# A change to a kernel

A Trainium2 kernel in raw Bass. Each change is traced through the code before it is run; then its result is given, and at the end why.

## The inputs

From the reference program:

~~~python
kernel_name = 'mk_decoder_preln_d2_seqx_r8_a91ad9'
~~~

The reference program's inputs, by name, type and shape:

~~~text
x: float32 [4, 256, 256]
itok_BxS_13_99985: int32 [4, 256]
ctx_2048: float32 [4, 256, 256]
L0_attn_Wq: float32 [256, 256]
L0_attn_bq: float32 [256]
L0_attn_Wk: float32 [64, 256]
L0_attn_bk: float32 [64]
L0_attn_Wv: float32 [64, 256]
L0_attn_bv: float32 [64]
L0_attn_Wo: float32 [256, 256]
L0_attn_bo: float32 [256]
L0_ffn_gate_w: float32 [8, 256]
L0_ffn_w1: float32 [8, 256, 352]
L0_ffn_w2: float32 [8, 176, 256]
L0_ffn_sw1: float32 [176, 256]
L0_ffn_sw2: float32 [176, 256]
L0_ffn_sw3: float32 [256, 176]
L1_attn_in_proj_w: float32 [2112, 256]
L1_attn_conv1d_weight: float32 [1536, 1, 4]
L1_attn_conv1d_bias: float32 [1536]
L1_attn_z_bias: float32 [512]
L1_attn_D: float32 [64]
L1_attn_out_proj_w: float32 [256, 512]
L1_ffn_gate_weight: float32 [8, 256]
L1_ffn_gate_up_weights: float32 [8, 352, 256]
L1_ffn_down_weights: float32 [8, 256, 176]
L1_ffn_shared_gate_up: float32 [704, 256]
L1_ffn_shared_down: float32 [256, 352]
~~~

## The kernel

This version passes the check below. Parts that the changes do not touch are left out, as marked.

~~~python
from contextlib import ExitStack
import numpy as np
import concourse.bass as bass
from concourse import mybir
ALU = mybir.AluOpType
ACT = mybir.ActivationFunctionType
AX = mybir.AxisListType
F32 = mybir.dt.float32
BF16 = mybir.dt.bfloat16
I32 = mybir.dt.int32
U32 = mybir.dt.uint32
P = 128
B, L, D = 4, 256, 256
TOK = B * L
NT = L // P
KD = D // P
EPS = 1e-5
NH, HD = 16, 16
NKV = 4
QSCALE = HD ** -0.5
NEG = -1e30
SLOTS = 6
KQ = SLOTS * HD
VW = 32
VOCAB, E0 = 12500, 4
PER_EXPERT = VOCAB // E0
NE, FE = 8, 176
HALF = TOK // 2
TH = HALF // P
ROUTED = NE * FE // P
SHARED = {"C": 2, "F": 3}
EARLY = KD * (384 + D) + E0 * KD * D + E0 * TOK // 2
WCOLS = KD * 2 * P + D
DI, NS, NG, NV = 512, 64, 8, 64
PV = DI // NV
CONV = DI + 2 * NG * NS
CT = CONV // P
KS = 4
NB = 12
HG = 4
NHG = NV // HG
LAG = 2
RR = 3 + 3 * HG
RA = HG // 2 * 3 * NHG
def schedule(stages):
    steps = []
    after = {s: stages[i + 1] if i + 1 < len(stages) else None for i, s in enumerate(stages)}
    def norm(s, b):
        if after[s] is not None:
            steps.append(("ln", after[s], b))
    def turn(s, b):
        if s is not None and s != "E":
            steps.append(("lt", s, b))
# ... lines 54 to 57 left out
    for s in stages:
# ... lines 59 to 112 left out
        elif s in "CF":
# ... lines 114 to 125 left out
                    norm(s, b)
                    late.append((nxt, b))
        elif s == "D":
            while late:
                turn(*late.pop(0))
            steps.append(("dt_in", s, 0))
            for i in range(CT // 2):
                steps.append(("din", s, (0, i)))
                if i:
                    steps.append(("th", s, (0, i - 1)))
                    steps.append(("silu", s, (0, i - 1)))
                if i < 4:
                    steps.append((("dt", "acum", "at", "dz")[i], s, 0))
            steps.append(("th", s, (0, CT // 2 - 1)))
            steps.append(("silu", s, (0, CT // 2 - 1)))
            for kind in ("zs", "xt", "cb"):
                steps.append((kind, s, 0))
            units = B * NT
            for u in range(units + 1):
# ... lines 145 to 148 left out
                    beside[LAG + 1] = [("dy_t", s, u - 1)]
                    beside[LAG + 3] = [("dy", s, u - 1)]
                if u < units:
                    beside.setdefault(1, []).append(("state", s, u))
                if u < units and b + 1 < B:
                    for i in range(3):
                        for hg, kind in ((1, "din"), (3, "th"), (4, "silu")):
                            beside.setdefault(4 * i + hg, []).append((kind, s, (b + 1, 3 * c + i)))
                if u + 1 < units:
                    for hg, kind in ((6, "dz"), (10, "at"), (11, "zs"), (13, "xt"), (14, "cb")):
                        beside.setdefault(hg, []).append((kind, s, u + 1))
                for hg in range(NHG if u < units else LAG + 4):
                    if u < units:
                        steps.append(("ssd", s, (u, hg)))
                    elif hg == 0:
                        steps.append(("ssd_end", s, units))
# ... lines 165 to 173 left out
    at = {r: {} for r in "TVAOGWY"}
    def fill(ring, *key):
        at[ring][key] = len(at[ring])
    for kind, s, i in steps:
        if kind in ("lt", "m_t", "gate", "cw_t", "dt_in", "at", "dy_t"):
# ... lines 179 to 210 left out
        if kind in ("b_y", "moe_y"):
# ... lines 212 to 234 left out
def decoder(nc, A, out, stages="ABCDEF"):
    steps = schedule(stages)
    at = number(steps)
    with ExitStack() as ctx:
        def sb(name, shape, dt=F32):
            return ctx.enter_context(nc.sbuf_tensor("s_" + name, shape, dt))
        def ps(name):
            return ctx.enter_context(nc.psum_tensor(name, [P, 512], F32))
        def sem(name):
            return ctx.enter_context(nc.semaphore(name))
        bank = [ps(f"bank{i}") for i in range(8)]
        V = bank[0:2]
        AR = [bank[2], bank[3], bank[6]]
        O = bank[4:6]
        T = bank[7]
        G = bank[0:4]
        CW = bank[4]
        Y = bank[5:7]
# ... lines 253 to 261 left out
        identb = sb("identb", [P, P], BF16)
        masks = sb("masks", [P, 2 * P], BF16)
        maskt = sb("maskt", [P, P], BF16)
# ... lines 265 to 273 left out
        NW = 3
# ... lines 275 to 289 left out
        convw = sb("convw", [P, CT, KS + 1])
        zb = sb("zb", [P, DI])
        dskip = sb("dskip", [P, NV])
        tri = sb("tri", [P, 2, P])
        ARENA = 27200
        arena = sb("arena", [P, ARENA])
        at_ = [0]
        def cut(words, dt=F32, parts=P):
            a = arena[0:parts, at_[0]:at_[0] + words]
            at_[0] += words
            assert at_[0] <= ARENA, at_
            return a if dt is F32 else a.bitcast(dt)
        QT = cut(2 * NH * L // 2, BF16).rearrange("p (c h q) -> p c h q", c=2, h=NH)
        KT = cut(2 * NH * L // 2, BF16).rearrange("p (c h q) -> p c h q", c=2, h=NH)
# ... lines 304 to 309 left out
        MT = cut(L // 2, BF16, 2 * NH)
        NPT = 4
        PT = cut(NPT * 512).rearrange("p (c n) -> p c n", c=NPT)
# ... lines 313 to 320 left out
        NA = 3
# ... lines 322 to 326 left out
        NRAW = 2
        raw = cut(NRAW * 2 * (KS - 1 + L)).rearrange("p (c i t) -> p c i t", c=NRAW, i=2)
        xs = cut(2 * CT * L).rearrange("p (c i t) -> p c i t", c=2, i=CT)
        zt = cut(DI)
        zs = cut(2 * DI).rearrange("p (c n) -> p c n", c=2)
        NU = B * NT
# ... lines 333 to 335 left out
        AT = cut(2 * P // 2, BF16, RA).rearrange("p (i s) -> p i s", i=2)
        nAT = cut(2 * P // 2, BF16, RA).rearrange("p (i s) -> p i s", i=2)
        RS, RZ = NHG * HG * P // 2, NHG * P // 2
        rows_s = [a.rearrange("p (j g s) -> p j g s", j=HG, g=NHG)
                  for a in (cut(RS, BF16, RR), early[0:RR, 0:RS].bitcast(BF16))]
        rows_z = [a.rearrange("p (g z) -> p g z", g=NHG)
                  for a in (cut(RZ, BF16, RR), early[0:RR, RS:RS + RZ].bitcast(BF16))]
        XS = NHG * P
# ... lines 344 to 348 left out
        XD = cut(DI)
        Du = cut(2 * DI).rearrange("p (c n) -> p c n", c=2)
        CBs = cut(2 * NG * P).rearrange("p (c g s) -> p c g s", c=2, g=NG)
        NM = 4
        M = cut(NM * 512).rearrange("p (c n) -> p c n", c=NM)
        stt = cut(NG // 2 * NS).rearrange("p (g n) -> p g n", g=NG // 2)
# ... lines 355 to 358 left out
        t_max, t_rest = yf, yo
        def sems(names):
            return [sem(n) for n in names.split()]
        x_in, const_in, attn_in, ctx_in, tok_in, gate_in, mix_in, hot_in = sems(
# ... lines 363 to 366 left out
        t_full, t_read, v_full, v_read, a_full, a_read, o_read = sems(
            "t_full t_read v_full v_read a_full a_read o_read")
# ... lines 369 to 371 left out
            "qk_ready v_copied parts_ready q_stacked stack_ready")
        mp_ready, m_landed, pv_used, attn_added = sems(
            "mp_ready m_landed pv_used attn_added")
        mask_ready, xm_ready, hb_ready, hm_ready, s_ready = sems("mask_ready xm_ready hb_ready hm_ready s_ready")
        gsub_ready, gexp_ready, cwp_ready = sems("gsub_ready gexp_ready cwp_ready")
        raw_cleared, conv_done, tanh_ready, xs_ready = sems("raw_cleared conv_done tanh_ready xs_ready")
        z_tanh = sem("z_tanh")
        zs_ready, nab_ready, u_ready, w_ready, ln_ready, dt_ready = sems(
            "zs_ready nab_ready u_ready w_ready ln_ready dt_ready")
        ap_ready, decin_ready, dec_ready, rows_landed = sems("ap_ready decin_ready dec_ready rows_landed")
        xsp_ready = sem("xsp_ready")
        du_ready, xd_ready, m_ready, m_used, yf_ready = sems("du_ready xd_ready m_ready m_used yf_ready")
        first = {s: i for i, s in enumerate(stages)}
        turned = [s for s in stages if s != "E"]
        attns = [s for s in stages if s in "AE"]
        def ln_index(s, b):
            return first[s] * B + b
        def attn_index(s, b):
            return attns.index(s) * B + b
        def xn_of(s, b):
            if s == "E":
                k = sum(t < s for t in turned) % 2
                return xnT[:, k].rearrange("p k t -> p (k t)").rearrange("p (n d) -> p n d", d=D)[:, NT * b:NT * b + NT, :]
            return xn[:, ln_index(s, b) % 2]
        def xnT_of(s):
            return xnT[:, turned.index(s) % 2]
        def added(s, b):
            if s in "AE":
                return attn_added, attn_index(s, b) + 1
            if s in "BCF":
                return y_read, at["Y"][s, b] + 1
            return v_read, at["V"]["dy", s, NT * b + 1] + 1
        def previous(s):
            return added(stages[first[s] - 1], B - 1)
        def ssd_on_pool(hg):
            return hg % 4 == 3
        out_v = out.rearrange("b (t p) d -> p (b t) d", p=P)
        x_v = A["x"].rearrange("b (t p) d -> p (b t) d", p=P)
        ctx_v = A["ctx"].rearrange("b (t p) d -> p (b t) d", p=P)
        def row(name, n):
            return A[name].rearrange("(a n) -> a n", a=1).to_broadcast([P, n])
        block = ctx.enter_context(nc.Block())
        m_pool = sem("m_pool")
        def g_other(s):
            return sum(k[0] == "b_h" for k in at["G"])
        def decayed(eng, e, s, i, mine):
            u, hg = i
            if ssd_on_pool(hg) != mine:
                return
            k = NHG * u + hg
            if hg < 4:
                eng.wait_ge(v_read, at["V"]["cb", s, u, 1] + 1)
            eng.wait_ge(a_read, at["A"]["ssd", s, u, hg] + 1)
            m = M[:, k % NM, :].rearrange("p (h z) -> p h z", h=HG)
            e.tensor_tensor(m, m, CBs[:, u % 2, hg // (NV // NG):NG:NG // HG, :],
                            ALU.mult).then_inc(m_sem(hg), 1)
        def m_sem(hg):
            return m_pool if ssd_on_pool(hg) else m_ready
        def m_value(u, hg):
            mine = [ssd_on_pool(q) == ssd_on_pool(hg) for q in range(NHG)]
            return u * sum(mine) + sum(mine[:hg + 1])
        def moe_half(s, hf):
            return 2 * (s == "F" and "C" in first) + hf
        def stage_of(ring, key):
            return key[0] if ring == "Y" else key[1]
        def w_all(s):
            return 2 * (SHARED[s] + ROUTED)
        def stack_end(k, t):
            s = attns[k // B]
            return at["A"]["stack_t", s, k % B, t, 2 if s == "A" else 3]
        @block.sync
        def _(sp):
# ... lines 444 to 457 left out
            sp.dma_start(wout[:, :, :], A["wout"]).then_inc(mix_in, 16)
            sp.dma_start(convw[:, :, :], A["convw"]).then_inc(mix_in, 16)
            sp.dma_start(zb[:, :], row("zb", DI)).then_inc(mix_in, 16)
            sp.dma_start(dskip[:, :], row("dskip", NV)).then_inc(mix_in, 16)
            sp.dma_start(tri[:, :, :], A["tri"]).then_inc(mix_in, 16)
            for kind, s, i in steps:
                if kind == "m_t":
# ... lines 465 to 504 left out
        def _(pool):
            g = nc.gpsimd
            own = [0]
            def link(ins):
                own[0] += 1
                ins.then_inc(pl, 1)
                pool.wait_ge(pl, own[0])
            link(g.memset(mhalf[:, :], -0.5))
            for kind, s, i in steps:
# ... lines 514 to 554 left out
                elif kind == "switch" and s == "D":
                    if first[s]:
                        pool.wait_ge(*previous(s))
                    for a in xsp:
                        g.memset(a, 0.0)
                    g.memset(raw[:, :, :, 0:KS - 1], 0.0).then_inc(raw_cleared, 1)
                    pool.wait_ge(raw_cleared, 1)
                elif kind == "dt":
                    pool.wait_ge(t_read, at["T"]["dt_in", s, i] + 1)
                    link(g.tensor_scalar(t_max, t_a, 0.0, None, ALU.max))
                    link(g.tensor_tensor(t_abs, t_max, t_max, ALU.add))
                    g.tensor_tensor(t_abs, t_abs, t_a, ALU.subtract).then_inc(nab_ready, 1)
                    pool.wait_ge(u_ready, 1)
                    g.tensor_scalar(t_1u, t_u, 1.0, None, ALU.add).then_inc(w_ready, 1)
                    pool.wait_ge(w_ready, 1)
                    link(g.tensor_scalar(t_rest, t_1u, -1.0, None, ALU.add))
                    g.tensor_tensor(t_u, t_u, t_rest, ALU.subtract).then_inc(w_ready, 1)
                elif kind == "xt":
                    c = i % 2
                    pool.wait_ge(a_read, at["A"]["xt", s, i, 0] + 1)
                    pool.wait_ge(dt_ready, 1)
                    if i >= 2:
                        pool.wait_ge(yf_ready, i - 1)
                    if i >= 2:
                        pool.wait_ge(m_used, NHG * (i - 1))
                    x5 = Xt[:, c, :].rearrange("p (j g q w) -> p g j q w", j=HG, g=HG, w=PV)
                    for h in range(HG):
                        ins = g.tensor_copy(xsp[c][:, :, h, :, h, :], x5[:, :, :, h, :])
                    ins.then_inc(xsp_ready, 1)
                    g.tensor_tensor(Du[:, c, :].rearrange("p (h w) -> p h w", w=PV),
                                    Xt[:, c, :].rearrange("p (h w) -> p h w", w=PV),
                                    ddt[:, i * NV:(i + 1) * NV].unsqueeze(2).to_broadcast([P, NV, PV]), ALU.mult).then_inc(du_ready, 1)
                    if c == 0:
                        pool.wait_ge(dec_ready, 1)
                        if i:
                            pool.wait_ge(t_full, at["T"]["state", s, i - 2] + 1)
                        g.tensor_tensor(XD.rearrange("p (h w) -> p h w", w=PV),
                                        Xt[:, c, :].rearrange("p (h w) -> p h w", w=PV),
                                        dec[:, i * NV:(i + 1) * NV].unsqueeze(2).to_broadcast([P, NV, PV]), ALU.mult).then_inc(xd_ready, 1)
                elif kind == "ssd":
                    decayed(pool, g, s, i, True)
        @block.scalar
        def _(act):
            a = nc.scalar
            own = [0]
            def link(ins):
                own[0] += 1
                ins.then_inc(ac, 1)
                act.wait_ge(ac, own[0])
            def start(s):
                if first[s]:
                    act.wait_ge(*previous(s))
            for kind, s, i in steps:
# ... lines 608 to 613 left out
                elif kind == "stack_t":
# ... lines 615 to 617 left out
                    for t in range(NT):
                        for j in range(3 if s == "A" else 4):
                            n = at["A"]["stack_t", s, i, t, j]
                            act.wait_ge(a_full, n + 1)
                            heads = 4 if j == 2 and s == "A" else 8
                            src = AR[n % 3][:, :].bitcast(BF16)[0:KQ, 0:heads * P].rearrange("p (h q) -> p h q", h=heads)
                            to = QT if j < 2 else KT
                            h0 = 8 * (j % 2)
                            a.copy(to[0:KQ, k % 2, h0:h0 + heads, t * P:(t + 1) * P], src).then_inc(a_read, 1)
                elif kind == "m_t":
                    k = attn_index(s, i)
# ... lines 629 to 647 left out
                elif kind == "o_t" and s == "A":
                    act.wait_ge(t_full, at["T"]["o_t", s, i] + 1)
                    if i:
                        act.wait_ge(v_full, at["V"]["o", s, i - 1] + 1)
                    a.copy(yT[:, :, :], T[:, :].rearrange("p (k q) -> p k q", k=KD)).then_inc(t_read, 1)
                elif kind == "b_h":
                    for f in range(KD):
# ... lines 655 to 659 left out
                elif kind == "gate":
                    act.wait_ge(t_full, at["T"]["gate", s, i] + 1)
                    h = 2 * (s == "F" and "C" in first) + i
                    if h:
                        act.wait_ge(cwp_ready, h)
                    a.copy(lg[:, :, :], T[:, 0:TH * NE].rearrange("p (t e) -> p t e", t=TH)).then_inc(t_read, 1)
                    act.wait_ge(gsub_ready, h + 1)
                    a.activation(g2[:, :, :], g1[:, :, :], ACT.Exp).then_inc(gexp_ready, 1)
                elif kind == "cw_t":
                    act.wait_ge(t_full, at["T"]["cw_t", s, i] + 1)
                    m = [v for (kk, ss, hh, jj), v in at["W"].items() if (ss, hh) < (s, i)]
                    if m:
                        act.wait_ge(cw_full, max(m) + 1)
                    a.copy(cwT[:, :], T[:, :].bitcast(BF16)[0:3 * NE, 0:HALF]).then_inc(t_read, 1)
                elif kind == "moe" and i[1] < SHARED[s] + ROUTED:
                    n = at["G"]["moe", s, i[0], i[1]]
# ... lines 676 to 679 left out
                elif kind == "din":
                    b, j = i
                    m = b * (CT // 2) + j
                    n = at["A"]["din", s, b, j]
                    act.wait_ge(a_full, n + 1)
                    if m >= NRAW:
                        act.wait_ge(xs_ready, m - NRAW + 1)
                    a.copy(raw[:, m % NRAW, :, KS - 1:], AR[n % 3][:, :].rearrange("p (i t) -> p i t", i=2)
                           ).then_inc(a_read, 1)
                elif kind == "th":
                    b, j = i
                    m = b * (CT // 2) + j
                    act.wait_ge(conv_done, KS * (m + 1))
                    a.activation(raw[:, m % NRAW, :, KS - 1:], xs[:, b % 2, 2 * j:2 * j + 2, :], ACT.Tanh
                                 ).then_inc(tanh_ready, 1)
                elif kind == "dt_in":
                    act.wait_ge(t_full, at["T"]["dt_in", s, i] + 1)
                    a.copy(t_a, T[:, :]).then_inc(t_read, 1)
                elif kind == "zs":
                    act.wait_ge(v_read, at["V"]["dz", s, i] + 1)
                    if i >= 2:
                        act.wait_ge(yf_ready, i - 1)
                    a.activation(zs[:, i % 2, :], zt[:, :], ACT.Tanh).then_inc(z_tanh, 1)
                elif kind == "dt":
                    act.wait_ge(nab_ready, 1)
                    a.activation(t_u, t_abs, ACT.Exp, scale=-1.0).then_inc(u_ready, 1)
                    act.wait_ge(w_ready, 1)
                    a.activation(t_abs, t_1u, ACT.Ln).then_inc(ln_ready, 1)
                elif kind == "acum":
                    for k, t in ((0, t_a), (1, t_u)):
                        act.wait_ge(t_full, at["T"]["acum", s, k] + 1)
                        a.copy(t, T[:, :]).then_inc(t_read, 1)
                    act.wait_ge(decin_ready, 1)
                    a.activation(dec, dec, ACT.Exp).then_inc(dec_ready, 1)
                elif kind == "at":
# ... lines 715 to 718 left out
                    a.copy(AT[:, :, :], src)
                    a.activation(nAT[:, :, :], src, ACT.Copy, scale=-1.0).then_inc(t_read, 1)
                elif kind == "xt":
                    n = at["A"]["xt", s, i, 0]
                    act.wait_ge(a_full, n + 1)
                    if i >= 2:
                        act.wait_ge(xsp_ready, i - 1)
                        act.wait_ge(du_ready, i - 1)
                        act.wait_ge(xd_ready, (i - 2) // 2 + 1)
                    a.copy(Xt[:, i % 2, :], AR[n % 3][:, :]).then_inc(a_read, 1)
                    if i % 2 == 0:
                        n = at["A"]["xt", s, i, 1]
# ... lines 731 to 747 left out
                elif kind == "y_t" and s == "D":
                    act.wait_ge(m_used, NHG * (i + 1))
                    if i:
                        act.wait_ge(v_full, at["V"]["dy", s, i - 1] + 1)
                    a.copy(ys, O[at["O"]["ssd", s, i] % 2][:, :]).then_inc(o_read, 1)
                elif kind == "dy_t":
                    act.wait_ge(t_full, at["T"]["dy_t", s, i] + 1)
                    if i:
                        act.wait_ge(v_full, at["V"]["dy", s, i - 1] + 1)
                    a.copy(yfT[:, :, :], T[:, :].rearrange("p (k q) -> p k q", k=DI // P)).then_inc(t_read, 1)
        @block.tensor
        def _(pe):
            mm = nc.tensor.matmul
            tr = nc.tensor.transpose
            def t_bank(*key):
                if at["T"][key]:
                    pe.wait_ge(t_read, at["T"][key])
                return T
            def v_bank(*key):
                n = at["V"][key]
                if n >= 2:
                    pe.wait_ge(v_read, n - 1)
                return V[n % 2]
            def a_bank(*key):
                n = at["A"][key]
                if n >= 3:
                    pe.wait_ge(a_read, n - 2)
                return AR[n % 3]
            def o_bank(*key):
                n = at["O"][key]
                if n >= 2:
                    pe.wait_ge(o_read, n - 1)
                return O[n % 2]
            def scan(s, u, hg):
                k = NHG * u + hg
                if hg == 0:
                    bk = o_bank("ssd", s, u)
                    pe.wait_ge(xsp_ready, u + 1)
                pe.wait_ge(m_sem(hg), m_value(u, hg))
                bk = O[at["O"]["ssd", s, u] % 2]
                quarter, h = divmod(hg, HG)
                for j in range(HG):
                    ins = mm(bk[j * 32:(j + 1) * 32, quarter * P:(quarter + 1) * P],
                             xsp[u % 2][:, quarter, h, j, :, :].rearrange("p q w -> p (q w)"),
                             M[:, k % NM, j * P:(j + 1) * P], start=(h == 0), stop=(h == HG - 1), skip_group_check=True)
                ins.then_inc(m_used, 1)
            pe.wait_ge(const_in, 64)
            for kind, s, i in steps:
# ... lines 796 to 1035 left out
                elif kind == "dz":
                    bk = v_bank("dz", s, i)
                    for k in range(KD):
                        ins = mm(bk[:, :], xnT_of(s)[:, k, i * P:(i + 1) * P], win[:, k, CONV:CONV + DI],
                                 start=(k == 0), stop=(k == KD - 1))
                    ins.then_inc(v_full, 1)
                elif kind == "dt_in":
                    bk = t_bank("dt_in", s, i)
# ... lines 1044 to 1049 left out
                elif kind == "acum":
                    pe.wait_ge(dt_ready, 1)
                    for k in range(2):
                        bk = t_bank("acum", s, k)
                        mm(bk[:, :], tri[:, k, :], t_max, start=True, stop=True).then_inc(t_full, 1)
                elif kind == "at":
                    bk = t_bank("at", s, i)
# ... lines 1057 to 1061 left out
                elif kind == "xt":
                    b, c = divmod(i, NT)
                    pe.wait_ge(xs_ready, (CT // 2) * (b + 1))
                    for part in range(2 if c == 0 else 1):
                        bk = a_bank("xt", s, i, part)
                        for k in range(4):
                            ins = tr(bk[:, k * P:(k + 1) * P], xs[:, b % 2, 4 * part + k, c * P:(c + 1) * P], ident[:, :])
                        ins.then_inc(a_full, 1)
                elif kind == "cb":
                    b, c = divmod(i, NT)
                    for par in range(2):
                        bk = v_bank("cb", s, i, par)
                        rows = slice(NS * par, NS * par + NS)
                        for g2_ in range(NG // 2):
                            ins = mm(bk[:, g2_ * P:(g2_ + 1) * P], xs[rows, b % 2, 4 + g2_, c * P:(c + 1) * P],
                                     xs[rows, b % 2, 8 + g2_, c * P:(c + 1) * P], start=True, stop=True)
                        ins.then_inc(v_full, 1)
                elif kind == "ssd":
                    u, hg = i
                    if hg == 0:
                        pe.wait_ge(rows_landed, 16 * 6 * (u + 1))
                    bk = a_bank("ssd", s, u, hg)
                    mm(bk[:, :], identb[:, :], maskt[:, :].unsqueeze(1).to_broadcast([P, HG, P]),
                       start=True, stop=False, skip_group_check=True)
                    mm(bk[:, :], rows_z[u % 2][:, hg, :], rows_s[u % 2][:, :, hg, :], start=False, stop=True,
                       skip_group_check=True).then_inc(a_full, 1)
                    k = NHG * u + hg - LAG
                    if k >= 0:
                        scan(s, *divmod(k, NHG))
                elif kind == "ssd_end":
                    for k in range(NHG * i - LAG, NHG * i):
                        scan(s, *divmod(k, NHG))
                elif kind == "state" and i % 2 == 0:
                    bk = t_bank("state", s, i)
                    pe.wait_ge(xd_ready, i // 2 + 1)
                    pe.wait_ge(a_read, at["A"]["xt", s, i, 1] + 1)
                    for g_ in range(NG):
                        lo = NS * (g_ % 2)
                        ins = mm(bk[lo:lo + NS, (g_ // 2) * NS:(g_ // 2 + 1) * NS], Bt[:, g_ * NS:(g_ + 1) * NS],
                                 XD[:, g_ * NS:(g_ + 1) * NS], start=True, stop=True)
                    ins.then_inc(t_full, 1)
                elif kind == "state":
                    b = i // NT
                    pe.wait_ge(t_read, at["T"]["state", s, i - 1] + 1)
                    for par in range(2):
                        bk = v_bank("state", s, i, par)
                        rows = slice(NS * par, NS * par + NS)
                        for g2_ in range(NG // 2):
                            ins = mm(bk[:, g2_ * NS:(g2_ + 1) * NS], xs[rows, b % 2, 8 + g2_, P:L], stt[rows, g2_, :],
                                     start=True, stop=True)
                        ins.then_inc(v_full, 1)
                elif kind == "dy_t":
                    bk = t_bank("dy_t", s, i)
                    pe.wait_ge(yf_ready, i + 1)
                    for k in range(DI // P):
                        ins = tr(bk[:, k * P:(k + 1) * P], yf[:, k * P:(k + 1) * P], ident[:, :])
                    ins.then_inc(t_full, 1)
                elif kind == "dy":
                    bk = v_bank("dy", s, i)
                    pe.wait_ge(t_read, at["T"]["dy_t", s, i] + 1)
                    for k in range(DI // P):
                        ins = mm(bk[:, 0:D], yfT[:, k, :], wout[:, k, :], start=(k == 0), stop=(k == DI // P - 1))
                    ins.then_inc(v_full, 1)
        @block.vector
        def _(dve):
            v = nc.vector
            own = [0]
            def link(ins):
                own[0] += 1
                ins.then_inc(dv, 1)
                dve.wait_ge(dv, own[0])
            dve.wait_ge(x_in, 64)
            for kind, s, i in steps:
                if kind == "ln":
# ... lines 1136 to 1141 left out
                    for t in range(NT):
                        link(v.bn_aggr(mv[:, c, t, :], stats[:, c, t, :]))
                    v.tensor_scalar(ve[:, c, :], mv[:, c, :, 1], EPS, None, ALU.add).then_inc(ve_ready, 1)
                    dve.wait_ge(rstd_ready, n + 1)
                    if s != "E":
# ... lines 1147 to 1299 left out
                elif kind == "moe" and i[1] < SHARED[s] + ROUTED:
# ... lines 1301 to 1305 left out
                    if w >= NA:
                        dve.wait_ge(w_used, w - NA + 1)
                    v.tensor_tensor(act_[:, w % NA, :], G[2 * (n % 2) + 1][:, :], sg[:, n % 2, :], ALU.mult).then_inc(g_read, 1)
                    if j >= SHARED[s]:
                        m = at["W"]["moe", s, hf, j]
                        dve.wait_ge(cw_full, m + 1)
                        dve.wait_ge(g_read, n + 1)
                        v.tensor_tensor(act_[:, w % NA, :], act_[:, w % NA, :], CW[:, :], ALU.mult).then_inc(cw_read, 1)
                elif kind == "switch" and s == "D":
                    dve.wait_ge(mix_in, 96)
                    dve.wait_ge(raw_cleared, 1)
                    link(v.tensor_scalar(convw[:, :, :], convw[:, :, :], 0.5, None, ALU.mult))
                    link(v.tensor_scalar(zb[:, :], zb[:, :], 0.5, None, ALU.mult))
                elif kind == "din":
                    b, j = i
                    m = b * (CT // 2) + j
                    dve.wait_ge(a_read, at["A"]["din", s, b, j] + 1)
                    if b >= 2:
                        dve.wait_ge(v_read, at["V"]["state", s, NT * (b - 2) + 1, 1] + 1)
                    for k in range(KS):
                        for h in range(2):
                            ct = 2 * j + h
                            o = xs[:, b % 2, ct, :]
                            w = convw[:, ct, KS - 1 - k:KS - k]
                            src = raw[:, m % NRAW, h, KS - 1 - k:KS - 1 - k + L]
                            if k == 0:
                                ins = v.tensor_scalar(o, src, w, convw[:, ct, KS:KS + 1], ALU.mult, ALU.add)
                            else:
                                ins = v.scalar_tensor_tensor(o, src, w, o, ALU.mult, ALU.add)
                        ins.then_inc(conv_done, 1)
                        if k < KS - 1:
                            dve.wait_ge(conv_done, KS * m + k + 1)
                elif kind == "silu":
                    b, j = i
                    m = b * (CT // 2) + j
                    dve.wait_ge(tanh_ready, m + 1)
                    half = xs[:, b % 2, 2 * j:2 * j + 2, :]
                    v.scalar_tensor_tensor(half, raw[:, m % NRAW, :, KS - 1:], 1.0, half, ALU.add, ALU.mult
                                           ).then_inc(xs_ready, 1)
                elif kind == "dz":
                    n = at["V"]["dz", s, i]
                    dve.wait_ge(v_full, n + 1)
                    v.scalar_tensor_tensor(zt[:, :], V[n % 2][:, :], 0.5, zb[:, :], ALU.mult, ALU.add).then_inc(v_read, 1)
                elif kind == "zs":
                    dve.wait_ge(z_tanh, i + 1)
                    v.scalar_tensor_tensor(zs[:, i % 2, :], zs[:, i % 2, :], 1.0, zt[:, :], ALU.add, ALU.mult
                                           ).then_inc(zs_ready, 1)
                elif kind == "dt":
# ... lines 1354 to 1360 left out
                    v.tensor_tensor(ddt.rearrange("p (u h) -> p u h", h=NV), ddt.rearrange("p (u h) -> p u h", h=NV),
                                    dskip[:, :].unsqueeze(1).to_broadcast([P, NU, NV]), ALU.mult).then_inc(dt_ready, 1)
                elif kind == "acum":
                    dve.wait_ge(t_read, at["T"]["acum", s, 1] + 1)
                    cum, last, d3 = (a.rearrange("p (b c h) -> p b c h", c=NT, h=NV) for a in (t_a, t_u, dec))
                    v.tensor_tensor(d3[:, :, 0], last[:, :, 0], cum[:, :, 0], ALU.subtract)
                    v.tensor_copy(d3[:, :, 1], cum[:, :, 1]).then_inc(decin_ready, 1)
                    cum, rest = (a.rearrange("p (u j g) -> p u j g", j=HG, g=NHG) for a in (t_a, t_rest))
                    link(v.tensor_copy(ap_[:, :, :, 0, :], cum))
                    link(v.tensor_tensor(rest, cum, ap_[:, :, :, 0, :], ALU.subtract))
                    link(v.tensor_copy(ap_[:, :, :, 1, :], rest))
                    v.tensor_tensor(ap_[:, :, :, 2, :], rest, ap_[:, :, :, 1, :], ALU.subtract).then_inc(ap_ready, 1)
                elif kind == "cb":
                    if i >= 2:
                        dve.wait_ge(m_pool, m_value(i - 2, NHG - 1))
                    for par in range(2):
                        n = at["V"]["cb", s, i, par]
                        dve.wait_ge(v_full, n + 1)
                        v.tensor_copy(CBs[:, i % 2, par:NG:2, :], V[n % 2][:, :].rearrange("p (g s) -> p g s", g=NG // 2)
                                      ).then_inc(v_read, 1)
                elif kind == "ssd":
                    decayed(dve, v, s, i, False)
                elif kind == "state" and i % 2 == 1:
                    dve.wait_ge(dec_ready, 1)
                    for par in range(2):
                        n = at["V"]["state", s, i, par]
                        dve.wait_ge(v_full, n + 1)
                        o4 = yo.rearrange("p (g j h w) -> p g j h w", g=NG // 2, j=2, w=PV)[:, :, par]
                        e4 = dec[:, i * NV:(i + 1) * NV].rearrange("p (g j h) -> p g j h", g=NG // 2, j=2)[:, :, par]
                        for g_ in range(NG // 2):
                            ins = v.tensor_tensor(o4[:, g_], V[n % 2][:, g_ * NS:(g_ + 1) * NS].rearrange("p (h w) -> p h w", w=PV),
                                                  e4[:, g_].unsqueeze(2).to_broadcast([P, NG, PV]), ALU.mult)
                        ins.then_inc(v_read, 1)
                elif kind == "y_t":
                    b, c = divmod(i, NT)
                    n = at["V"]["y_t", s, i]
                    dve.wait_ge(v_full, n + 1)
                    dve.wait_ge(du_ready, i + 1)
                    dve.wait_ge(zs_ready, i + 1)
                    if i:
                        dve.wait_ge(t_full, at["T"]["dy_t", s, i - 1] + 1)
                    def quarters(a):
                        return a.rearrange("p (j g f) -> p g j f", j=HG, g=HG)
                    v.tensor_tensor(quarters(yf), V[n % 2][:, :].rearrange("p (g j f) -> p g j f", g=HG, j=HG),
                                    quarters(Du[:, c, :]), ALU.add).then_inc(v_read, 1)
                    dve.wait_ge(v_read, n + 1)
                    if c:
                        dve.wait_ge(v_read, at["V"]["state", s, i, 1] + 1)
                        link(v.tensor_tensor(yf, yf, yo, ALU.add))
                    v.tensor_tensor(yf, yf, zs[:, c, :], ALU.mult).then_inc(yf_ready, 1)
                elif kind == "dy":
                    n = at["V"]["dy", s, i]
                    dve.wait_ge(v_full, n + 1)
                    v.tensor_tensor(x[:, i, :], x[:, i, :], V[n % 2][:, 0:D], ALU.add).then_inc(v_read, 1)
def layouts(inp):
    bf = np.dtype("bfloat16")
    f = {k: np.asarray(v) for k, v in inp.items()}
    def rows(w):
        return np.ascontiguousarray(w.reshape(-1, P, w.shape[1]).transpose(1, 0, 2))
# ... lines 1420 to 1433 left out
    def tiles(gate, up, down, n):
        pad = n * P - gate.shape[1]
        gate, up = (np.pad(w, ((0, 0), (0, pad))).reshape(KD, P, n, P) for w in (gate, up))
        down = np.pad(down, ((0, pad), (0, 0))).reshape(n, P, D)
        gu = np.stack([gate, up], 3).transpose(2, 1, 0, 3, 4).reshape(n, P, 2 * KD * P)
        return np.concatenate([gu, down], 2)
    def cat(w):
        return w.transpose(1, 0, 2).reshape(D, NE * FE)
# ... lines 1442 to 1459 left out
    turn = np.tile(np.cos(theta) + np.sin(theta), (1, 2)).astype(np.float32)
    arrays["rope"] = np.ascontiguousarray(np.concatenate([np.tile(turn * np.float32(QSCALE), (1, NH)), np.tile(turn, (1, NKV))],
                                                         1).reshape(NT, P, -1).transpose(1, 0, 2))
    expert = (np.arange(ROUTED * P) // FE).reshape(ROUTED, P)
    arrays["sel"] = np.tile(expert[None] == np.arange(NE)[:, None, None], (3, 1, 1)).astype(bf)
    arrays["iota"] = np.tile(np.arange(NE, dtype=np.float32), (P, 1))
    arrays["tri"] = np.stack([-(i[:, None] <= i[None, :]).astype(np.float32), -np.ones((P, P), np.float32)], 1)
    arrays["onehot"] = np.tile(np.repeat(np.eye(HG), 3, 0)[:, :, None, None], (1, 1, NHG, P)).astype(bf)
    arrays["ones3"] = np.ones((3, NHG, P)).astype(bf)
    return arrays
def kernel(**inputs):
    import concourse.bacc as bacc
    from concourse.bass_utils import run_bass_kernel_spmd
    nc = bacc.Bacc("TRN2", target_bir_lowering=False, num_devices=1)
    arrays = layouts(inputs)
    args = {n: nc.dram_tensor(f"in_{n}", a.shape, mybir.dt.from_np(a.dtype), kind="ExternalInput").ap()
            for n, a in arrays.items()}
    out = nc.dram_tensor("out_x", (B, L, D), F32, kind="ExternalOutput").ap()
    decoder(nc, args, out)
    r = run_bass_kernel_spmd(nc, [{f"in_{n}": a for n, a in arrays.items()}], core_ids=[0])
    return r.results[0]["out_x"]
~~~

## The check

Each version is built for the chip and then run in the instruction-level simulator with its race detector on. The run must end, and the outputs must be finite and agree with the reference within bounds. A version can fail by a data race, a semaphore race, a deadlock, NaN or inf, wrong values, a read of memory that it has not written, or a refusal by the build. The simulator fills memory that was never written with NaN and refuses most reads of bytes that still belong to an earlier tile.

## Change 1, to the kernel above

~~~diff
--- before.py
+++ after.py
@@ -39,7 +39,7 @@
 NB = 12
 HG = 4
 NHG = NV // HG
-LAG = 2
+LAG = 3
 RR = 3 + 3 * HG
 RA = HG // 2 * 3 * NHG
 def schedule(stages):
@@ -129,13 +129,16 @@
             while late:
                 turn(*late.pop(0))
             steps.append(("dt_in", s, 0))
+            steps.append(("dt", s, 0))
             for i in range(CT // 2):
                 steps.append(("din", s, (0, i)))
                 if i:
                     steps.append(("th", s, (0, i - 1)))
                     steps.append(("silu", s, (0, i - 1)))
-                if i < 4:
-                    steps.append((("dt", "acum", "at", "dz")[i], s, 0))
+                for k in range(1, KS):
+                    steps.append(("tap", s, (0, i, k)))
+                if i in (1, 2, 3):
+                    steps.append((("acum", "at", "dz")[i - 1], s, 0))
             steps.append(("th", s, (0, CT // 2 - 1)))
             steps.append(("silu", s, (0, CT // 2 - 1)))
             for kind in ("zs", "xt", "cb"):
@@ -152,10 +155,14 @@
                     beside.setdefault(1, []).append(("state", s, u))
                 if u < units and b + 1 < B:
                     for i in range(3):
-                        for hg, kind in ((1, "din"), (3, "th"), (4, "silu")):
-                            beside.setdefault(4 * i + hg, []).append((kind, s, (b + 1, 3 * c + i)))
+                        pair = (b + 1, 3 * c + i)
+                        beside.setdefault(3 * i, []).append(("din", s, pair))
+                        for k in range(1, KS):
+                            beside.setdefault(3 * i + k, []).append(("tap", s, (*pair, k)))
+                        beside.setdefault(3 * i + 4, []).append(("th", s, pair))
+                        beside.setdefault(3 * i + 5, []).append(("silu", s, pair))
                 if u + 1 < units:
-                    for hg, kind in ((6, "dz"), (10, "at"), (11, "zs"), (13, "xt"), (14, "cb")):
+                    for hg, kind in ((7, "dz"), (9, "at"), (10, "zs"), (12, "xt"), (13, "cb")):
                         beside.setdefault(hg, []).append((kind, s, u + 1))
                 for hg in range(NHG if u < units else LAG + 4):
                     if u < units:
@@ -375,7 +382,7 @@
         mask_ready, xm_ready, hb_ready, hm_ready, s_ready = sems("mask_ready xm_ready hb_ready hm_ready s_ready")
         gsub_ready, gexp_ready, cwp_ready = sems("gsub_ready gexp_ready cwp_ready")
         raw_cleared, conv_done, tanh_ready, xs_ready = sems("raw_cleared conv_done tanh_ready xs_ready")
-        z_tanh = sem("z_tanh")
+        z_tanh, halved = sems("z_tanh halved")
         zs_ready, nab_ready, u_ready, w_ready, ln_ready, dt_ready = sems(
             "zs_ready nab_ready u_ready w_ready ln_ready dt_ready")
         ap_ready, decin_ready, dec_ready, rows_landed = sems("ap_ready decin_ready dec_ready rows_landed")
@@ -403,33 +410,14 @@
             return v_read, at["V"]["dy", s, NT * b + 1] + 1
         def previous(s):
             return added(stages[first[s] - 1], B - 1)
-        def ssd_on_pool(hg):
-            return hg % 4 == 3
         out_v = out.rearrange("b (t p) d -> p (b t) d", p=P)
         x_v = A["x"].rearrange("b (t p) d -> p (b t) d", p=P)
         ctx_v = A["ctx"].rearrange("b (t p) d -> p (b t) d", p=P)
         def row(name, n):
             return A[name].rearrange("(a n) -> a n", a=1).to_broadcast([P, n])
         block = ctx.enter_context(nc.Block())
-        m_pool = sem("m_pool")
         def g_other(s):
             return sum(k[0] == "b_h" for k in at["G"])
-        def decayed(eng, e, s, i, mine):
-            u, hg = i
-            if ssd_on_pool(hg) != mine:
-                return
-            k = NHG * u + hg
-            if hg < 4:
-                eng.wait_ge(v_read, at["V"]["cb", s, u, 1] + 1)
-            eng.wait_ge(a_read, at["A"]["ssd", s, u, hg] + 1)
-            m = M[:, k % NM, :].rearrange("p (h z) -> p h z", h=HG)
-            e.tensor_tensor(m, m, CBs[:, u % 2, hg // (NV // NG):NG:NG // HG, :],
-                            ALU.mult).then_inc(m_sem(hg), 1)
-        def m_sem(hg):
-            return m_pool if ssd_on_pool(hg) else m_ready
-        def m_value(u, hg):
-            mine = [ssd_on_pool(q) == ssd_on_pool(hg) for q in range(NHG)]
-            return u * sum(mine) + sum(mine[:hg + 1])
         def moe_half(s, hf):
             return 2 * (s == "F" and "C" in first) + hf
         def stage_of(ring, key):
@@ -591,8 +579,6 @@
                         g.tensor_tensor(XD.rearrange("p (h w) -> p h w", w=PV),
                                         Xt[:, c, :].rearrange("p (h w) -> p h w", w=PV),
                                         dec[:, i * NV:(i + 1) * NV].unsqueeze(2).to_broadcast([P, NV, PV]), ALU.mult).then_inc(xd_ready, 1)
-                elif kind == "ssd":
-                    decayed(pool, g, s, i, True)
         @block.scalar
         def _(act):
             a = nc.scalar
@@ -684,12 +670,19 @@
                     act.wait_ge(a_full, n + 1)
                     if m >= NRAW:
                         act.wait_ge(xs_ready, m - NRAW + 1)
-                    a.copy(raw[:, m % NRAW, :, KS - 1:], AR[n % 3][:, :].rearrange("p (i t) -> p i t", i=2)
-                           ).then_inc(a_read, 1)
+                    act.wait_ge(halved, 1)
+                    if b >= 2:
+                        act.wait_ge(v_read, at["V"]["state", s, NT * (b - 2) + 1, 1] + 1)
+                    pair = AR[n % 3][:, :].rearrange("p (i t) -> p i t", i=2)
+                    for h in range(2):
+                        ct = 2 * j + h
+                        a.activation(xs[:, b % 2, ct, :], pair[:, h, :], ACT.Identity,
+                                     bias=convw[:, ct, KS:KS + 1], scale=convw[:, ct, KS - 1:KS])
+                    a.copy(raw[:, m % NRAW, :, KS - 1:], pair).then_inc(a_read, 1)
                 elif kind == "th":
                     b, j = i
                     m = b * (CT // 2) + j
-                    act.wait_ge(conv_done, KS * (m + 1))
+                    act.wait_ge(conv_done, (KS - 1) * (m + 1))
                     a.activation(raw[:, m % NRAW, :, KS - 1:], xs[:, b % 2, 2 * j:2 * j + 2, :], ACT.Tanh
                                  ).then_inc(tanh_ready, 1)
                 elif kind == "dt_in":
@@ -783,7 +776,7 @@
                 if hg == 0:
                     bk = o_bank("ssd", s, u)
                     pe.wait_ge(xsp_ready, u + 1)
-                pe.wait_ge(m_sem(hg), m_value(u, hg))
+                pe.wait_ge(m_ready, k + 1)
                 bk = O[at["O"]["ssd", s, u] % 2]
                 quarter, h = divmod(hg, HG)
                 for j in range(HG):
@@ -1069,22 +1062,21 @@
                         ins.then_inc(a_full, 1)
                 elif kind == "cb":
                     b, c = divmod(i, NT)
-                    for par in range(2):
-                        bk = v_bank("cb", s, i, par)
-                        rows = slice(NS * par, NS * par + NS)
-                        for g2_ in range(NG // 2):
-                            ins = mm(bk[:, g2_ * P:(g2_ + 1) * P], xs[rows, b % 2, 4 + g2_, c * P:(c + 1) * P],
+                    banks = [v_bank("cb", s, i, par) for par in range(2)]
+                    for g2_ in range(NG // 2):
+                        for par in range(2):
+                            rows = slice(NS * par, NS * par + NS)
+                            ins = mm(banks[par][:, g2_ * P:(g2_ + 1) * P], xs[rows, b % 2, 4 + g2_, c * P:(c + 1) * P],
                                      xs[rows, b % 2, 8 + g2_, c * P:(c + 1) * P], start=True, stop=True)
-                        ins.then_inc(v_full, 1)
+                            if g2_ == NG // 2 - 1:
+                                ins.then_inc(v_full, 1)
                 elif kind == "ssd":
                     u, hg = i
                     if hg == 0:
                         pe.wait_ge(rows_landed, 16 * 6 * (u + 1))
                     bk = a_bank("ssd", s, u, hg)
-                    mm(bk[:, :], identb[:, :], maskt[:, :].unsqueeze(1).to_broadcast([P, HG, P]),
-                       start=True, stop=False, skip_group_check=True)
-                    mm(bk[:, :], rows_z[u % 2][:, hg, :], rows_s[u % 2][:, :, hg, :], start=False, stop=True,
-                       skip_group_check=True).then_inc(a_full, 1)
+                    mm(bk[:, :], rows_z[u % 2][:, hg, :], rows_s[u % 2][:, :, hg, :], start=True, stop=True
+                       ).then_inc(a_full, 1)
                     k = NHG * u + hg - LAG
                     if k >= 0:
                         scan(s, *divmod(k, NHG))
@@ -1103,13 +1095,14 @@
                 elif kind == "state":
                     b = i // NT
                     pe.wait_ge(t_read, at["T"]["state", s, i - 1] + 1)
-                    for par in range(2):
-                        bk = v_bank("state", s, i, par)
-                        rows = slice(NS * par, NS * par + NS)
-                        for g2_ in range(NG // 2):
-                            ins = mm(bk[:, g2_ * NS:(g2_ + 1) * NS], xs[rows, b % 2, 8 + g2_, P:L], stt[rows, g2_, :],
-                                     start=True, stop=True)
-                        ins.then_inc(v_full, 1)
+                    banks = [v_bank("state", s, i, par) for par in range(2)]
+                    for g2_ in range(NG // 2):
+                        for par in range(2):
+                            rows = slice(NS * par, NS * par + NS)
+                            ins = mm(banks[par][:, g2_ * NS:(g2_ + 1) * NS], xs[rows, b % 2, 8 + g2_, P:L],
+                                     stt[rows, g2_, :], start=True, stop=True)
+                            if g2_ == NG // 2 - 1:
+                                ins.then_inc(v_full, 1)
                 elif kind == "dy_t":
                     bk = t_bank("dy_t", s, i)
                     pe.wait_ge(yf_ready, i + 1)
@@ -1315,26 +1308,20 @@
                     dve.wait_ge(mix_in, 96)
                     dve.wait_ge(raw_cleared, 1)
                     link(v.tensor_scalar(convw[:, :, :], convw[:, :, :], 0.5, None, ALU.mult))
-                    link(v.tensor_scalar(zb[:, :], zb[:, :], 0.5, None, ALU.mult))
-                elif kind == "din":
-                    b, j = i
+                    v.tensor_scalar(zb[:, :], zb[:, :], 0.5, None, ALU.mult).then_inc(halved, 1)
+                elif kind == "tap":
+                    b, j, k = i
                     m = b * (CT // 2) + j
-                    dve.wait_ge(a_read, at["A"]["din", s, b, j] + 1)
-                    if b >= 2:
-                        dve.wait_ge(v_read, at["V"]["state", s, NT * (b - 2) + 1, 1] + 1)
-                    for k in range(KS):
-                        for h in range(2):
-                            ct = 2 * j + h
-                            o = xs[:, b % 2, ct, :]
-                            w = convw[:, ct, KS - 1 - k:KS - k]
-                            src = raw[:, m % NRAW, h, KS - 1 - k:KS - 1 - k + L]
-                            if k == 0:
-                                ins = v.tensor_scalar(o, src, w, convw[:, ct, KS:KS + 1], ALU.mult, ALU.add)
-                            else:
-                                ins = v.scalar_tensor_tensor(o, src, w, o, ALU.mult, ALU.add)
-                        ins.then_inc(conv_done, 1)
-                        if k < KS - 1:
-                            dve.wait_ge(conv_done, KS * m + k + 1)
+                    if k == 1:
+                        dve.wait_ge(a_read, at["A"]["din", s, b, j] + 1)
+                    else:
+                        dve.wait_ge(conv_done, (KS - 1) * m + k - 1)
+                    for h in range(2):
+                        ct = 2 * j + h
+                        o = xs[:, b % 2, ct, :]
+                        ins = v.scalar_tensor_tensor(o, raw[:, m % NRAW, h, KS - 1 - k:KS - 1 - k + L],
+                                                     convw[:, ct, KS - 1 - k:KS - k], o, ALU.mult, ALU.add)
+                    ins.then_inc(conv_done, 1)
                 elif kind == "silu":
                     b, j = i
                     m = b * (CT // 2) + j
@@ -1371,15 +1358,20 @@
                     link(v.tensor_copy(ap_[:, :, :, 1, :], rest))
                     v.tensor_tensor(ap_[:, :, :, 2, :], rest, ap_[:, :, :, 1, :], ALU.subtract).then_inc(ap_ready, 1)
                 elif kind == "cb":
-                    if i >= 2:
-                        dve.wait_ge(m_pool, m_value(i - 2, NHG - 1))
                     for par in range(2):
                         n = at["V"]["cb", s, i, par]
                         dve.wait_ge(v_full, n + 1)
-                        v.tensor_copy(CBs[:, i % 2, par:NG:2, :], V[n % 2][:, :].rearrange("p (g s) -> p g s", g=NG // 2)
-                                      ).then_inc(v_read, 1)
+                        v.scalar_tensor_tensor(CBs[:, i % 2, par:NG:2, :], V[n % 2][:, :].rearrange("p (g s) -> p g s", g=NG // 2),
+                                               -1.0, tri[:, 0, :].unsqueeze(1).to_broadcast([P, NG // 2, P]),
+                                               ALU.mult, ALU.mult).then_inc(v_read, 1)
                 elif kind == "ssd":
-                    decayed(dve, v, s, i, False)
+                    u, hg = i
+                    if hg == 0:
+                        dve.wait_ge(v_read, at["V"]["cb", s, u, 1] + 1)
+                    dve.wait_ge(a_read, at["A"]["ssd", s, u, hg] + 1)
+                    m = M[:, (NHG * u + hg) % NM, :].rearrange("p (h z) -> p h z", h=HG)
+                    v.scalar_tensor_tensor(m, m, 1.0, CBs[:, u % 2, hg // (NV // NG):NG:NG // HG, :],
+                                           ALU.min, ALU.mult).then_inc(m_ready, 1)
                 elif kind == "state" and i % 2 == 1:
                     dve.wait_ge(dec_ready, 1)
                     for par in range(2):
~~~

### Trace

1. The hunks in order.
 - `LAG` 2→3: shifts `scan` against the `ssd` steps (M slots, `m_used`) and the `beside` keys.
 - First `D` steps: `dt` moves ahead of `din`; new `tap` steps (k = 1..3).
 - `beside`: din at 3i, taps at 3i+1..3i+3, th at 3i+4, silu at 3i+5; dz 7, at 9, zs 10, xt 12, cb 13.
 - Semaphore `halved` added; `m_pool`, `decayed`, `m_sem`, `m_value` and Pool's `ssd` branch removed.
 - ACT `din`: writes `xs` (tap 0) and `raw`; `th` counts 3 per pair.
 - PE `scan`: waits `m_ready` k+1. `cb` and `state`: two V banks interleaved. `ssd`: mask matmul removed.
 - DVE: `switch`, `tap`, `cb` (times -tri), `ssd` (min 1, then mult).

2. LAG against the four M slots. At step k PE fills the A bank and then runs `scan(k-3)`, which waits `m_ready >= k-2`, that is DVE's ssd k-3. Could ACT's write of M slot k%4 need a scan not yet issued? Slot k%4 was last read by scan k-4, issued at PE step k-1, so a wait for it is satisfiable. (ACT's ssd lines are left out.) First trip: k=3 runs scan 0. Middle: k=16 runs scan 13, k=19 runs scan 16 with hg=0. End: `ssd_end` runs the last three, 125, 126 and 127. The tail has LAG+4=7 trips, reaching key LAG+3=6 (`dy`). No cycle here.

3. `m_ready`. Only DVE increments it now, once for each hg, so value k+1 is exactly unit k. All uses of `m_pool` in printed lines are gone. Its `cb` wait guarded CBs against Pool reads; Pool no longer reads CBs. DVE alone writes and reads CBs; the read after the write is covered at hg=0 by `v_read >= at["V"]["cb", s, u, 1] + 1` (par 0 is the lower count), and the overwrite of unit i-2's slot by DVE's `v_full` wait in `cb`, since PE issues those matmuls after `scan` has waited `m_ready` for unit i-2. Closed.

4. `dt` before `din`. ACT copies `t_a` at dt_in; Pool waits `t_read`, ACT waits `nab_ready`, Pool waits `u_ready`. PE has no dt work. `acum` stays at i=1, after dt, so its `dt_ready` wait is met. No engine's dt needs a din. The DVE dt lines are partly left out.

5. ACT `din` writes `xs`. Who else holds those bytes at the first write? `act.wait_ge(halved, 1)` follows DVE's wait on `raw_cleared`, which Pool increments after waiting `previous(s)`. The earlier stage is therefore finished. For b=2, m=12, ACT waits `xs_ready >= 11` and the `v_read` of state unit 1, par 1. PE matmuls complete in program order, per the Trainium skill's tensor engine page, so PE reads of that xs half by xt and cb of units 0 and 1 are done too. Din for b=2 starts in unit 2; state 1 stands in unit 1, so there is no cycle.

6. Identity takes `bias=convw[:, ct, KS:KS+1]` and `scale=convw[:, ct, KS-1:KS]`. The ScalarE page of the Trainium skill allows per-partition pointers for both, with a PSUM input. The value x*w3+bias is the old k=0 tap. `convw` was halved under `link`, before `halved` rises, so ACT reads the finished copy.

7. `zb` lost its `link`. Does DVE's `dz` read it unguarded? The dz step comes at i=3; before it `tap` (0,0,1) waits `a_read` of din 0, which ACT raises only after `halved >= 1`. That puts the zb write before dz.

8. Tap counts. Pair m, tap k≥2 waits 3m+k-1; m=0: 1, 2; m=4: 13, 14; m=23: 70, 71. The h=1 instruction increments, so each wait is exactly its predecessor. `th` waits 3(m+1). Tap 1 waits `a_read`, raised by the raw copy behind two ACT activations with no increment of their own; ACT is a strict FIFO and the xs writes precede that copy. Raw slot m%2 is refilled after `xs_ready >= m-1`, hence after silu m-2. Taps read raw columns from 0, cleared by Pool before DVE's `raw_cleared` wait.

9. Order inside a unit. hg 3: tap(p0,3), din(p1); hg 4: th(p0), tap(p1,1); hg 5: silu(p0); hg 6: tap(p1,3), din(p2), needing silu(p0) from hg 5; hg 10: th(p2); hg 11: silu(p2); xt at 12 waits 6(b+1) `xs_ready`, met by then; cb at 13. dz at 7 precedes zs at 10. Every such wait points to an earlier step. The three din of a unit fall at 0, 3, 6, each pair two behind its silu.

10. `cb` and `state` interleaving. `v_bank` for n and n+1 waits n-1 and n; entry n-1 is read by an earlier DVE step. Is it a collision? Row tiles 0-63 and 64-127 may run together, and the PSUM page of the Trainium skill forbids different row tiles in one bank; V[n%2] and V[(n+1)%2] differ. The par 0 increment at g2_=3 follows par 0's last matmul, and par 1 then touches only the other bank. Counts stay in ring order. Each matmul is start and stop, so cleared bits do no harm.

11. Mask. `tri[s,t]` is -(s<=t); CBs has source s on partitions (lhsT tiles 4+g2_) and target t on the free axis. CB·(-1)·tri leaves CB for s<=t and 0 above the diagonal. M has the same layout: scan contracts over partitions s. The operands are one PSUM tensor plus SBUF tri, legal; DVE waited `mix_in` 96, so tri has landed.

12. Without maskt, the exponent for s>t is positive and may be large. Could exp give inf, and inf·0 NaN? `ALU.min` with 1.0 first makes it 1, then times 0 gives 0. Valid entries are decays of at most 1, so min leaves them apart from rounding. An inf may exist in M between ACT and DVE; its size depends on input values left out, and it reaches no output. Whether a passing inf there is reported cannot be told. The single `ssd` matmul has start and stop, and fills the whole bank.

13. Pool without `ssd`. Its xt branch carries its own waits (`a_read`, `dt_ready`, `yf_ready`, `m_used`, `dec_ready`, `t_full`). For u+1 at hg 12 it needs `m_used >= 16u`, long met with LAG 3. None depended on the removed branch.

14. Forecast: no certain fault found. The riskiest new access is ACT's write of `xs`, closed by `act.wait_ge(halved, 1)` and the state `v_read` wait. The remaining doubt is the transient inf in M, bounded by the min, and the left-out ACT ssd waits. A pass is expected.

Verdict before the run: it passes the check (chance of passing: 77 in 100).

### Result

The version produced NaN or inf.

~~~text
NonfiniteError: dt.float32@bank6_set:[[512, 128], [1, 512]]_acted has 1416 nonfinite elements, 2.16064453125%
~~~

## Trying a fix

Step 12 found this: bank6 is AR[2], and the 1416 nonfinite elements of its 512-wide "acted" pattern are likely that step's transient inf, caught before ALU.min. The exponent must be bounded before the left-out Exp, so the removed maskt matmul returns to "ssd".

~~~diff
--- before.py
+++ after.py
@@ -1076,6 +1076,8 @@
                         pe.wait_ge(rows_landed, 16 * 6 * (u + 1))
                     bk = a_bank("ssd", s, u, hg)
-                    mm(bk[:, :], rows_z[u % 2][:, hg, :], rows_s[u % 2][:, :, hg, :], start=True, stop=True
-                       ).then_inc(a_full, 1)
+                    mm(bk[:, :], identb[:, :], maskt[:, :].unsqueeze(1).to_broadcast([P, HG, P]),
+                       start=True, stop=False, skip_group_check=True)
+                    mm(bk[:, :], rows_z[u % 2][:, hg, :], rows_s[u % 2][:, :, hg, :], start=False, stop=True,
+                       skip_group_check=True).then_inc(a_full, 1)
                     k = NHG * u + hg - LAG
                     if k >= 0:
~~~

The mask is added in PSUM before the activation reads the bank, so the entries above the diagonal become exp of a very negative number, as in the passing kernel. The tri product and the min stay and then change nothing but rounding. One increment of a_full per unit is kept, so no count moves. The remaining risk is a second fault in the new tap schedule or the LAG of 3, which this early stop may have hidden. Chance of passing: 85 in 100.

The patched version passed the check.

The run confirms that masking before the activation removes the nonfinite values; it was not run on a chip. This cures the fault, keeps the rest of the change and gives up its saved mask matmul. `ALU.min` and the `tri` product in `cb` are now likely redundant; `acum` still needs `tri`. "entries above the diagonal" should read s>t, below it; "One increment of a_full per unit" should read per `ssd` step, 16 a unit. The mask's value and ACT's exponential in `ssd` rest on left-out lines.

## Why change 1 failed

The deciding rule comes from the message: a nonfinite activation result fails, whatever later steps make of it. Before the change, the `identb`/`maskt` product entered the exponent in PSUM, so the s>t entries, where the difference of cumulative decays is likely positive, were suppressed before the exponential. On a chip the min would, by arithmetic, turn +inf into 1 and the output would likely be right; that was not run.

The trace in hindsight. Step 12 found the inf and misjudged its weight. It answered that an inf "reaches no output" and left open whether a passing inf is reported. The check lists NaN or inf as a failure of its own, and the message names an activation's result rather than an output. Step 12 itself took the exponent for s>t as positive, and the printed lines point that way, though those that form `t_max` and fill the rows are left out: `tri` holds negative ones, the decays accumulate over 128 positions, and the removed `maskt` matmul was the only printed term that bounded the s>t entries before the activation. The magnitude depends on inputs not shown, so overflow was a strong risk rather than a certainty.

Step 14 called the inf a "remaining doubt" "bounded by the min"; the min bounds what DVE reads from M, not what the activation produces. Step 11's masking algebra holds for finite M, but its "above the diagonal" is a slip: with s on the partitions and t on the free axis, the zeroed entries s>t lie below the diagonal. The patched version keeps the new schedule of steps 2 to 10 and the `tri` and min lines of steps 11 and 12.

To carry over. When a change moves a mask or a bound from before an exponential to after it, bound the unmasked exponent against fp32's exponential limit, and treat an inf in the intermediate as a failure where the check covers values on the way.
